# A change to a kernel

A Trainium2 kernel in raw Bass. Each change is traced through the code before it is run; then its result is given, and at the end why.

## The inputs

From the reference program:

~~~python
kernel_name = 'mk_conv_preact_d2_conv_nhwc256_9af07e'
~~~

The reference program's inputs, by name, type and shape:

~~~text
x: float32 [16, 112, 112, 256]
L0_conv_kernel: float32 [3, 3, 256, 1]
L1_conv_ca_w1: float32 [16, 256]
L1_conv_ca_w2: float32 [256, 16]
L1_conv_lsa_w: float32 [7, 7, 2, 1]
L1_conv_A: float32 [1, 16]
L1_conv_d_w: float32 [1, 1]
L1_conv_d_b: float32 [1]
L1_conv_B_w: float32 [16, 1]
L1_conv_B_b: float32 [16]
L1_conv_C_w: float32 [16, 1]
L1_conv_C_b: float32 [16]
L1_conv_bn_gamma: float32 [256]
L1_conv_bn_beta: float32 [256]
~~~

## The kernel

This version passes the check below. Parts that the changes do not touch are left out, as marked.

~~~python
import concourse.bass as bass
from concourse import mybir
from contextlib import ExitStack
def binary_conv_then_gated_ssm_block(
    nc: bass.Bass,
    x_d: bass.AP,
    conv_k_d: bass.AP,
    w1_d: bass.AP,
    w2_d: bass.AP,
    lsa_d: bass.AP,
    A_d: bass.AP,
    d_w_d: bass.AP,
# ... lines 13 to 20 left out
):
# ... lines 22 to 27 left out
    P = 128
    NB, H, W, C = x_d.shape
    HW = H * W
    NJ = C // P
    GS = C // 32
    RS = 16
    NS = H // RS
    SP = RS * W
    NT = SP // P
    TG = NT // 2
    TP = TG * P
    RT = TP // W
    HB = RT // 2 * W
    NTILE = NS * NJ * 2
# ... lines 42 to 48 left out
    NRED = w1_d.shape[2]
# ... lines 50 to 55 left out
    assert HB * 2 == TP and NT % 2 == 0 and NB % GI == 0
# ... lines 57 to 62 left out
    with ctx:
# ... lines 64 to 72 left out
        xm = [stage[:, 3 * SP + b * TP:3 * SP + (b + 1) * TP] for b in range(2)]
# ... lines 74 to 81 left out
        SQ = TP // 4
        srow = [hsum[:, SP // 2 + b * 2 * SQ:SP // 2 + (b + 1) * 2 * SQ].rearrange("p (a n) -> p a n", a=2)
                for b in range(2)]
        scratch = sb("scratch", [P, 4 * TP], fp16)
        packed, low_p = ([scratch[:, (2 * k + b) * TP:(2 * k + b + 1) * TP] for b in range(2)] for k in range(2))
# ... lines 87 to 91 left out
        groups = sb("groups", [P, P])
        over_c = sb("over_c", [P, 32])
        lowsum_p = sb("lowsum_p", [P, NJ, NS])
        ones3 = sb("ones3", [3, P], bf16)
        w1 = sb("w1", [P, NJ, NRED])
        w2 = sb("w2", [NRED, C])
        xsum_p = sb("xsum_p", [P, NJ, 2 * NS])
        x1max_p = sb("x1max_p", [P, NJ, 2 * NS])
        x1sq_p = sb("x1sq_p", [P, NJ, NS])
        xsum = sb("xsum", [P, NJ])
        mean0 = sb("mean0", [P, NJ])
        nmean0 = sb("nmean0", [P, NJ])
        st = sb("st", [P, 16, NJ])
        fc_in = sb("fc_in", [P, NJ, 2])
        hid2 = sb("hid2", [NRED, 2])
        hid = sb("hid", [NRED, 1])
        cur = sb("cur", [P, 2, NJ])
        gbias = sb("gbias", [P, NJ])
        par = sb("par", [P, NB, 2 * NJ])
        bnsum = sb("bnsum", [P, NB, 2 * NJ])
        pmax = sb("pmax", [P, 2 * NS, TG])
        gammas = sb("gammas", [P, NJ])
        betas = sb("betas", [P, NJ])
        psum = pb("psum", [P, 8 * 512])
        bank = [psum[:, b * 1024:(b + 1) * 1024] for b in range(4)]
# ... lines 117 to 127 stand in the diff
            return t[:, j, s * SP:(s + 1) * SP]
        NU = H2 // RT
        assert NU == NS and NTILE == 4 * NU and NU >= 4
        def unit_px(u, part):
            p0 = part * H2 * W + u * TP
            return p0, p0 + TP
        def unit_part(j, u, part):
            p0, p1 = unit_px(u, part)
            return xt[:, j, p0:p1]
        def unit(j, u):
            return xt[:, j, :].rearrange("p (a n) -> p a n", a=2)[:, :, u * TP:(u + 1) * TP]
        def banks(t, n):
            return t.rearrange("p (b n) -> p b n", n=512)[:, :, 0:n]
        class Steps:
            def __init__(self, eng, done, base):
                self.eng, self.done, self.base, self.n = eng, done, base, 0
            def __call__(self, ins):
                ins.then_inc(self.done, 1)
                self.n += 1
                self.eng.wait_ge(self.done, self.base + self.n)
        holds = sem("holds")
        def hold(eng, done, value):
            eng.wait_ge(done, value)
            eng.sem_inc(holds, 1)
        scol = sb("scol", [P, 6])
# ... lines 153 to 163 left out
        evacuated = sem("evacuated")
# ... lines 165 to 169 left out
        unpack_in = sem("unpack_in")
# ... lines 171 to 174 left out
        stored = [sem(f"stored{u}") for u in range(NU)]
        sums_made = sem("sums_made")
        st_made = sem("st_made")
        st_steps = sem("st_steps")
        var_made = sem("var_made")
        ln_made = sem("ln_made")
        rstd_made = sem("rstd_made")
        fc_in_made = sem("fc_in_made")
        hid_made = sem("hid_made")
        hid_in = sem("hid_in")
        gate_made = sem("gate_made")
        gexp_in = sem("gexp_in")
        gexp_made = sem("gexp_made")
        gate_in = sem("gate_in")
        g_in = [sem(f"g_in{b}") for b in range(4)]
        gated = sem("gated")
        maxed = sem("maxed")
        sum_out = [sem(f"sum_out{b}") for b in range(2)]
        max_turned = sem("max_turned")
        reduced = sem("reduced")
        summed = sem("summed")
        averaged = sem("averaged")
        feats_out = sem("feats_out")
        SIGN_STEPS = 2 * NJ + NJ * NU
        ST1, ST2, ST3, ST5, ST6 = 7, 6, 8, 1, 6
# ... lines 200 to 205 stand in the diff
            @block.sync
            def _(sp):
                def load_x(i, p):
                    p0, p1 = unit_px(p // 2, p % 2)
                    sp.dma_start(xin[p % 3], x_strips[i, p0:p1, :].rearrange("(p t) c -> p t c", t=TG)
                                 ).then_inc(x_in[p % 3], 16)
                def load_next_x(i, p):
                    sp.wait_ge(turned, i * NTILE + 2 * (p - 3) + 2)
                    load_x(i, p)
                def load_g(i, c):
                    sp.dma_start(xg[c % 4], x1_d[i, :, :, c * TP:(c + 1) * TP].rearrange("j c n -> c j n")
                                 ).then_inc(g_in[c % 4], 16)
                def load_next_g(i, c):
                    sp.wait_ge(maxed, i * NP + c - 3)
                    sp.wait_ge(summed, i * NP + c - 3)
                    load_g(i, c)
                def store(i, u):
                    sp.wait_ge(added, i * NTILE + 4 * (u + 1))
                    for part in range(2):
                        p0, p1 = unit_px(u, part)
                        sp.dma_start(x1_d[i, :, :, p0:p1].rearrange("j c n -> c j n"),
                                     xt[:, :, p0:p1]).then_inc(stored[u], 16)
                def sums_out(i, s):
                    sp.wait_ge(averaged, i * NP + 2 * s + 2)
                    sp.dma_start(feat_d[0, i, s * SP:(s + 1) * SP].rearrange("(a q n) -> q a n", a=2, q=4),
                                 srow[s % 2][0:P:32, :, :]).then_inc(sum_out[s % 2], 16)
                def max_out(i):
                    sp.wait_ge(reduced, i * NRED_STEPS + NRED_STEPS)
                    sp.dma_start(feat_d[1, i, :].rearrange("(s p t) -> p s t", s=2 * NS, p=P),
                                 pmax[:, :, :]).then_inc(feats_out, 16)
                for dst, src in ((kraw, conv_k_d), (w1, w1_d), (w2, w2_d), (gammas, gamma_d), (betas, beta_d)):
                    sp.dma_start(dst[:], src).then_inc(params_in, 16)
                for p in range(3):
                    load_x(0, p)
                for p in range(3, NP):
                    load_next_x(0, p)
                for src, col in ((A_d[0, :], 0), (B_w_d[:, 0], 1), (B_b_d, 2), (C_w_d[:, 0], 3), (C_b_d, 4)):
                    for i in range(GI):
                        sp.dma_start(scol[i * NST:(i + 1) * NST, col:col + 1],
                                     src.rearrange("(n o) -> n o", o=1)).then_inc(p2_params, 16)
                for src, col in ((d_w_d[0, :], 0), (d_b_d, 1)):
# ... lines 247 to 284 stand in the diff
                for u in range(NU):
                    sp.wait_ge(stored[u], 32 * NB)
                sp.wait_ge(feats_out, 16 * NB + 1)
                for b in range(2):
                    sp.wait_ge(sum_out[b], NB * 16 * turns(b, 2, NS) + 1)
            @block.gpsimd
            def _(pool):
                steps = Steps(pool, consts_made, 0)
                steps(nc.gpsimd.memset(ident[:, :], 0.0))
                steps(nc.gpsimd.affine_select(out=ident[:, :], in_=ident[:, :], compare_op=ALU.not_equal, fill=1.0,
                                              base=0, pattern=[[-1, P]], channel_multiplier=1))
                steps(nc.gpsimd.memset(groups[:, :], 1.0))
                view = groups[:, :].rearrange("p (g c) -> p g c", c=GS)
                steps(nc.gpsimd.affine_select(out=view, in_=view, compare_op=ALU.is_ge, fill=0.0,
                                              base=0, pattern=[[-GS, P // GS], [0, GS]], channel_multiplier=1))
                steps(nc.gpsimd.affine_select(out=view, in_=view, compare_op=ALU.is_ge, fill=0.0,
                                              base=GS - 1, pattern=[[GS, P // GS], [0, GS]], channel_multiplier=-1))
                steps(nc.gpsimd.memset(ones3[:, :], 1.0))
                steps(nc.gpsimd.memset(signs_raw[:, :], HALF))
                steps(nc.gpsimd.memset(over_c[:, :], 1.0 / C))
            @block.scalar
            def _(act):
                nc.scalar.preload_act_table_set("natural_log_exp_and_others")
                for b in range(2):
                    act.sem_inc(sum_out[b], 1)
                def evacuate(i, n, reuse):
                    u, part, j = n // 4, n // 2 % 2, n % 2
                    if reuse and n % 4 == 0:
                        act.wait_ge(stored[u], i * 32)
# ... lines 314 to 320 stand in the diff
                    u, j = divmod(k, NJ)
                    act.wait_ge(convolved, i * (NU * NJ) + k + 1)
                    if not (first and k < 2):
                        act.wait_ge(added, i * NTILE + 2 * k - 2)
                    nc.scalar.activation(packed[k % 2].rearrange("p (b n) -> p b n", b=2),
                                         banks(turn[k % 2], HB), ACT.Identity, bias=border[:, j:j + 1],
                                         accum_out=packsum_p[:, j, u:u + 1]).then_inc(unpack_in, 1)
                def square(i, u, j, first):
                    act.wait_ge(added, i * NTILE + 4 * (u + 1))
                    if not (first and u == 0 and j == 0):
                        act.wait_ge(squared, i * (NU * NJ) + u * NJ + j)
                    nc.scalar.activation(squares.rearrange("p (a n) -> p a n", a=2), unit(j, u),
                                         ACT.Square, bias=nmean0[:, j:j + 1],
                                         accum_out=x1sq_p[:, j, u:u + 1]).then_inc(squared, 1)
                def inverse_deviation(i):
                    act.wait_ge(var_made, i + 1)
                    nc.scalar.activation(st[:, 6, :], st[:, 5, :], ACT.Ln).then_inc(ln_made, 1)
                    act.wait_ge(ln_made, i + 1)
                    nc.scalar.activation(st[:, 7, :], st[:, 6, :], ACT.Exp, scale=-0.5).then_inc(rstd_made, 1)
                def hidden(i):
                    act.wait_ge(hid_made, i + 1)
                    nc.scalar.activation(hid2[:, :], hid_ps, ACT.Relu, accum_out=hid[:, 0:1]).then_inc(hid_in, 1)
                def gate_exp(i):
                    act.wait_ge(gexp_in, i + 1)
                    nc.scalar.activation(st[:, 12, :], st[:, 11, :], ACT.Exp).then_inc(gexp_made, 1)
                def apply_gate(i, c, resident=False):
                    b = c % 4
                    if c == 0:
                        act.wait_ge(gate_in, i + 1)
                    if resident and c >= 4:
                        act.wait_ge(maxed, i * NP + c - 3)
                        act.wait_ge(summed, i * NP + c - 3)
                    if not resident:
                        act.wait_ge(g_in[b], i * (16 * turns(b, 4, NP)) + 16 * (c // 4 + 1))
                    for j in range(NJ):
                        src = xt[:, j, c * TP:(c + 1) * TP] if resident else xg[b][:, j, :]
                        ins = nc.scalar.activation(xg[b][:, j, :], src, ACT.Identity, bias=gbias[:, j:j + 1],
                                                   scale=cur[:, 1, j:j + 1])
                    ins.then_inc(gated, 1)
                def average(i, c):
                    s, b = c // 2, c // 2 % 2
# ... lines 362 to 420 stand in the diff
                    apply_gate(NB - 1, c, True)
                    if c >= 1:
                        average(NB - 1, c - 1)
                average(NB - 1, NP - 1)
            @block.vector
            def _(dve):
                dve.wait_ge(params_in, 80)
                dve.wait_ge(consts_made, 8)
                steps = Steps(dve, taps_made, 0)
                steps(nc.vector.tensor_scalar(kval[:, :, :], kraw[:, :, :], 0.0, 4.0, ALU.is_ge, ALU.mult))
                steps(nc.vector.tensor_scalar(kval[:, :, :], kval[:, :, :], -2.0, None, ALU.add))
                steps(nc.vector.tensor_reduce(border[:, :], kval[:, :, :], AX, ALU.add))
                steps(nc.vector.tensor_scalar(border[:, :], border[:, :], -HALF, None, ALU.mult))
                for j in range(NJ):
                    for t in range(9):
                        steps(nc.vector.tensor_scalar(taps[:, j, t, :], ident[:, :], kval[:, j, t:t + 1], None, ALU.mult))
                def sums_of_x(i):
                    dve.wait_ge(evacuated, i * NTILE + NTILE)
                    nc.vector.tensor_reduce(xsum[:, :], xsum_p[:, :, :], AX, ALU.add).then_inc(xsum_made, 1)
                def mean_of_x(i):
                    steps = Steps(dve, mean_steps, i * 2)
                    dve.wait_ge(grp_made, i + 1)
                    steps(nc.vector.tensor_scalar(mean0[:, :], grp_ps, 1.0 / (GS * HW), None, ALU.mult))
                    steps(nc.vector.tensor_scalar(nmean0[:, :], mean0[:, :], -1.0, None, ALU.mult))
                def compare(dst, rows_of, j, op1, v):
# ... lines 446 to 465 left out
                def add_convolution(i, u, j):
                    k = 2 * u + j
                    b = k % 2
                    base = i * (3 * NU * NJ) + 3 * k
                    dve.wait_ge(unpack_in, i * (NU * NJ) + k + 1)
# ... lines 471 to 483 left out
                def image_sums(i):
                    steps = Steps(dve, st_steps, i * ST_STEPS)
                    dve.wait_ge(added, i * NTILE + NTILE)
# ... lines 487 to 489 left out
                    dve.wait_ge(unpack_steps, i * (3 * NU * NJ) + 3 * NU * NJ)
# ... lines 491 to 521 left out
                def gate_argument(i):
                    steps = Steps(dve, st_steps, i * ST_STEPS + ST1 + ST2 + ST3)
                    dve.wait_ge(gate_made, i + 1)
                    steps(nc.vector.tensor_scalar(st[:, 11, :], gate_ps, -1.0, 80.0, ALU.mult, ALU.min))
# ... lines 526 to 530 left out
                    steps(nc.vector.tensor_scalar(st[:, 13, :], st[:, 12, :], 1.0, None, ALU.add))
                    steps(nc.vector.reciprocal(st[:, 14, :], st[:, 13, :]))
                    steps(nc.vector.tensor_tensor(cur[:, 1, :], rs, st[:, 14, :], ALU.mult))
                    steps(nc.vector.tensor_scalar(cur[:, 0, :], m1, -1.0, None, ALU.mult))
                    steps(nc.vector.tensor_copy(par[:, bass.ds(i, 1), :],
                                                cur[:, :, :].rearrange("p (o a) j -> p o (a j)", o=1)))
                    steps(nc.vector.tensor_tensor(gbias[:, :], cur[:, 0, :], cur[:, 1, :], ALU.mult))
                    dve.sem_inc(gate_in, 1)
                    assert steps.n == ST6
                def max_halves(i, c):
                    dve.wait_ge(gated, i * NP + c + 1)
                    if c >= 2:
                        dve.wait_ge(max_turned, i * NRED_STEPS + 2 * (c - 1))
                    nc.vector.tensor_tensor(xm[c % 2], xg[c % 4][:, 0, :], xg[c % 4][:, 1, :], ALU.max
                                            ).then_inc(maxed, 1)
                def reduce_blocks(i, c):
                    if c == 0:
                        dve.wait_ge(feats_out, i * 16 + 1)
                    for q in range(2):
                        t0, t1 = 4 * q, min(4 * q + 4, TG)
                        dve.wait_ge(max_turned, i * NRED_STEPS + 2 * c + q + 1)
                        nc.vector.tensor_reduce(pmax[:, c, t0:t1],
                                                max_ps[q][:, 0:(t1 - t0) * P].rearrange("p (t c) -> p t c", c=P),
                                                AX, ALU.max).then_inc(reduced, 1)
                sums_of_x(0)
# ... lines 556 to 602 stand in the diff
                for c in range(NP):
                    if c + 1 < NP:
                        max_halves(NB - 1, c + 1)
                    reduce_blocks(NB - 1, c)
            @block.tensor
            def _(pe):
                pe.wait_ge(consts_made, 8)
                def turn_tile(i, n, first=False):
                    p, j = divmod(n, 2)
# ... lines 612 to 629 stand in the diff
                def hidden(i):
                    pe.wait_ge(fc_in_made, i + 1)
                    for j in range(NJ):
                        ins = nc.tensor.matmul(hid_ps, w1[:, j, :], fc_in[:, j, :], start=j == 0, stop=j == NJ - 1)
                    ins.then_inc(hid_made, 1)
                def gate(i):
                    pe.wait_ge(hid_in, i + 1)
                    for j in range(NJ):
                        ins = nc.tensor.matmul(gate_ps[:, j:j + 1], w2[:, j * P:(j + 1) * P], hid[:, :],
                                               start=True, stop=True)
                    ins.then_inc(gate_made, 1)
                def channel_sums(i, c):
# ... lines 642 to 648 stand in the diff
                def blocks_back(i, c):
                    pe.wait_ge(maxed, i * NP + c + 1)
                    for q in range(2):
                        if c >= 1:
                            pe.wait_ge(reduced, i * NRED_STEPS + 2 * c + q - 1)
                        for t in range(4 * q, min(4 * q + 4, TG)):
                            ins = nc.tensor.transpose(max_ps[q][:, (t - 4 * q) * P:(t - 4 * q + 1) * P],
                                                      xm[c % 2].rearrange("c (p t) -> c t p", t=TG)[:, t, :],
                                                      ident[:, :])
                        ins.then_inc(max_turned, 1)
                for n in range(NTILE):
# ... lines 660 to 676 stand in the diff
                                r = u * RT + b * (RT // 2) + dh
                                moving = signs[:, j, r:r + RT // 2, dw:dw + W]
# ... lines 679 to 732 stand in the diff
        def piece(k, n=SP, parts=P):
            return flat[0:parts, k * SP:k * SP + n]
        NQ = NB * NPQ
        assert NQ <= SP and NB * W <= SP
        pix = [piece(k, NQ) for k in range(5)]
        scan_in = [[piece(3 * b + k, TC) for k in range(3)] for b in range(2)]
        decay, bm, hs = ([piece(k + b, TC) for b in range(2)] for k in (6, 8, 10))
        cm = [stage[:, 3 * SP:4 * SP], hsum]
        yrow = [piece(12, TC, GI), piece(13, TC, GI)]
        carry = sb("carry", [P, 1])
        bands = stage[0:H, 0:KS * 2 * H].rearrange(
            "p (d k h) -> p d k h", d=KS, k=2)
        WQ = W + KS - 1
        fpad = [xc[k][0:H, :, :].rearrange("p j n -> p (j n)")[:, 0:NB * WQ].rearrange("p (b w) -> p b w", w=WQ)
                for k in range(2)]
        s_out, y_in = (signs_raw[0:H, 2 * k * SP:2 * (k + 1) * SP].bitcast(fp32)[:, 0:NB * W] for k in range(2))
        assert NB * WQ <= NJ * SP
        split = stage[0:H, SP:3 * SP].bitcast(bf16)[:, 0:3 * NB * W].rearrange(
            "p (k n) -> p k n", k=3)
        p2_consts = sem("p2_consts")
        feat_in = sem("feat_in")
        pads_made = sem("pads_made")
        conv_in = sem("conv_in")
        delta_steps = sem("delta_steps")
# ... lines 757 to 778 left out
        IB = max(1, 512 // W)
        NSB = -(-NB // IB)
        with nc.Block() as block:
# ... lines 782 to 785 left out
            def evac_y(act, n):
# ... lines 787 to 789 left out
                nc.scalar.activation(yrow[n % 2].rearrange("p (b n) -> p b n", b=4),
                                     y_ps, ACT.Identity).then_inc(y_evac, 1)
            @block.sync
            def _(sp):
# ... lines 794 to 804 left out
                for g in range(NGRP):
                    for c in range(NCH):
# ... lines 807 to 810 left out
                        for k, src in ((0, feat_d[0]), (1, ssm_d[0]), (2, ssm_d[1])):
                            rows = src[g * GI:(g + 1) * GI, c * TC:(c + 1) * TC].rearrange("i (o t) -> i o t", o=1)
# ... lines 813 to 827 left out
            def _(pool):
# ... lines 829 to 838 left out
                for n in range(NGRP * NCH):
# ... lines 840 to 843 left out
                    R = GI * NST
# ... lines 845 to 849 left out
            def _(act):
# ... lines 851 to 854 left out
                R = GI * NST
# ... lines 856 to 876 left out
            def _(dve):
# ... lines 878 to 899 left out
                for dh in range(KS):
                    for m in range(2 * KS):
                        dw, k = divmod(m, 2)
                        n, at = dh * 2 * KS + m, (dh * KS + dw) * 2 + k
                        if dh == 0:
                            ins = nc.vector.tensor_scalar(bands[:, dw, k, :], shifts[:, 0:H], lsa[:, at:at + 1],
                                                          None, ALU.mult)
                        else:
                            dve.wait_ge(band_steps, n - 2 * KS + 1)
                            ins = nc.vector.scalar_tensor_tensor(
                                bands[:, dw, k, :], shifts[:, dh:dh + H], lsa[:, at:at + 1], bands[:, dw, k, :],
                                ALU.mult, ALU.add)
                        ins.then_inc(band_steps, 1)
                R = GI * NST
# ... lines 914 to 937 left out
            def _(pe):
                def convolve(b):
                    k = min(IB, NB - b * IB)
                    out = s_bank[b // 2][0:H, (b % 2) * 512:(b % 2) * 512 + k * W]
                    for dw in range(KS):
                        for f in range(2):
                            last = nc.tensor.matmul(out, bands[:, dw, f, :], fpad[f][:, b * IB:b * IB + k, dw:dw + W],
                                                    start=dw == 0 and f == 0, stop=dw == KS - 1 and f == 1)
                    last.then_inc(s_made, 1)
                pe.wait_ge(band_steps, KS * 2 * KS)
                pe.wait_ge(conv_in, 16 * 2)
                R = GI * NST
                for n in range(NGRP * NCH):
# ... lines 951 to 953 left out
                    for q in range(4):
                        last = nc.tensor.matmul(y_ps[:, q, :], states[0:R, :],
                                                hs[n % 2][0:R, q * (TC // 4):(q + 1) * (TC // 4)],
                                                start=True, stop=True)
                    last.then_inc(y_made, 1)
# ... lines 959 to 971 left out
        def broadcast_gate(dst, s):
            for b in range(4):
                last = nc.tensor.matmul(dst[:, b, :], ones3[:, :],
                                        gate_rows[:, s * SP + b * BW:s * SP + (b + 1) * BW], start=True, stop=True)
            return last
# ... lines 977 to 995 left out
        with nc.Block() as block:
            @block.sync
            def _(sp):
                for s in range(NS):
                    load_slot(sp, arrived3, 0, s)
                def step(it, more):
                    for n in range(NN):
                        if n < NS or more:
                            sp.wait_ge(u_made3, it * (2 * NN) + 2 * (n + 1) + U3)
                            load_slot(sp, arrived3, it * 2 + n // NS + 1, n % NS)
                if NIT > 1:
                    with sp.Fori(0, NIT - 1) as it:
# ... lines 1008 to 1010 left out
            def _(pe):
                with pe.Fori(0, NIT) as it:
# ... lines 1013 to 1017 left out
            def _(act):
                act.sem_inc(squared3, Q3)
                with act.Fori(0, NIT) as it:
# ... lines 1021 to 1031 left out
            def _(dve):
                dve.sem_inc(u_made3, U3)
                with dve.Fori(0, NIT) as it:
# ... lines 1035 to 1096 left out
        with nc.Block() as block:
            @block.sync
            def _(sp):
                for s in range(NS):
                    sp.sem_inc(arrived4[s], 32)
                def step(it, more):
                    for n in range(NN):
                        h, s = divmod(n, NS)
                        sp.wait_ge(staged, it * (NN * TG) + (n + 1) * TG + E4)
                        sp.dma_start(out_strips[place(it, h), s * SP:(s + 1) * SP, :].rearrange("(p t) c -> p t c", t=NT),
                                     outs[n % 2][:, :, :]).then_inc(written[n % 2], 16)
                        if n < NS or more:
                            load_slot(sp, arrived4, place(it, h + 1), s)
                step(0, True)
                if NIT > 2:
                    with sp.Fori(1, NIT - 1) as it:
# ... lines 1113 to 1117 left out
            def _(pe):
# ... lines 1119 to 1125 left out
                def step(it, more):
                    for n in range(NN):
                        if n + 2 < NN or more:
                            spread(it, n + 2)
                        pe.wait_ge(x2_made, it * (2 * NN) + 2 * (n + 1) + X4)
                        for k in range(TG):
                            if k != 3:
                                pe.wait_ge(staged, it * (NN * TG) + n * TG + (k if k > 3 else k + 1))
                            for v in range(2):
                                for j in range(NJ):
                                    block_in = slots[n % NS][:, j, :].rearrange("c (p t) -> c t p", t=NT)[:, 2 * k + v, :]
                                    last = nc.tensor.transpose(
                                        out_ps[k % 4][:, v * C + j * P:v * C + (j + 1) * P], block_in, ident[:, :])
                            last.then_inc(turned4, 1)
                step(0, True)
                if NIT > 2:
                    with pe.Fori(1, NIT - 1) as it:
# ... lines 1143 to 1145 left out
            def _(act):
# ... lines 1147 to 1157 left out
                def step(it, more):
                    for n in range(NN):
                        if n + 1 < NN or more:
                            relu(it, n + 1)
                        act.wait_ge(written[n % 2], it * (16 * NS) + 16 * (n // 2) + W4)
                        for k in range(TG):
                            act.wait_ge(turned4, it * (NN * TG) + n * TG + k + 1)
                            nc.scalar.activation(outs[n % 2][:, 2 * k:2 * k + 2, :].rearrange("p t c -> p (t c)"),
                                                 out_ps[k % 4], ACT.Identity).then_inc(staged, 1)
                step(0, True)
                if NIT > 2:
                    with act.Fori(1, NIT - 1) as it:
# ... lines 1170 to 1172 left out
            def _(dve):
# ... lines 1174 to 1188 left out
                def step(it, more):
                    for n in range(NN):
                        if n + 1 < NN or more:
# ... lines 1192 to 1198 left out
                if NIT > 2:
                    with dve.Fori(1, NIT - 1) as it:
# ... lines 1201 to 1233 left out
~~~

## The check

Each version is built for the chip and then run in the instruction-level simulator with its race detector on. The run must end, and the outputs must be finite and agree with the reference within bounds. A version can fail by a data race, a semaphore race, a deadlock, NaN or inf, wrong values, a read of memory that it has not written, or a refusal by the build. The simulator fills memory that was never written with NaN and refuses most reads of bytes that still belong to an earlier tile.

## Change 1, to the kernel above

~~~diff
--- before.py
+++ after.py
@@ -117,11 +117,10 @@
         turn = bank[0:2]
         tile_ps = bank[2]
         max_ps = [bank[3][:, 0:512], bank[3][:, 512:1024]]
-        sum_ps = [turn[b][:, 0:SQ] for b in range(2)]
         grp_ps = tile_ps[:, 1008:1008 + NJ]
         st_ps = tile_ps[:, 1000:1000 + 2 * NJ]
-        hid_ps = max_ps[0][0:NRED, 144:146]
-        gate_ps = max_ps[0][:, 152:152 + NJ]
+        hid_ps = tile_ps[0:NRED, 960:962]
+        gate_ps = tile_ps[:, 980:980 + NJ]
         x_strips = x_d.rearrange("b h w c -> b (h w) c")
         out_strips = out_d.rearrange("b h w c -> b (h w) c")
         def strip(t, j, s):
@@ -200,6 +199,10 @@
         ST_STEPS = ST1 + ST2 + ST3 + ST5 + ST6
         NP = 2 * NU
         NRED_STEPS = 2 * NP
+        def sum_ps(c):
+            return (tile_ps if c >= 11 else turn[0 if c >= 9 else c % 2])[:, 0:SQ]
+        def turned_ps(n):
+            return turn[1] if n >= 4 * (NU - 2) and n % 2 else tile_ps
         def turns(b, ring, n):
             return (n + ring - 1 - b) // ring
         with nc.Block() as block:
@@ -247,38 +250,40 @@
                     sp.dma_start(dcol[:, col:col + 1],
                                  src.rearrange("(n o) -> n o", o=1).broadcast_to([P, 1])).then_inc(p2_params, 16)
                 sp.dma_start(lsa[:, :], lsa_d.broadcast_to([H, KS * KS * 2])).then_inc(lsa_in, 16)
-                def image(i, first, last):
-                    if not last:
+                def image(i):
+                    more, channels = i + 1 < NB, i >= 1
+                    if more:
                         sp.wait_ge(turned, i * NTILE + NTILE)
                         for p in range(3):
                             load_x(i + 1, p)
-                    if not first:
+                    if i >= 2:
+                        sums_out(i - 2, NS - 1)
+                        max_out(i - 2)
+                    if channels:
                         for u in range(NU):
                             sp.wait_ge(stored[u], i * 32)
                         for c in range(4):
                             load_g(i - 1, c)
                     for h in range(NP):
-                        if h % 2 and h >= 3:
+                        if h >= 2 and h % 2 == 0:
                             store(i, h // 2 - 1)
-                        if h >= 4 and not last:
+                        if h >= 4 and more:
                             load_next_x(i + 1, h - 1)
-                        if h >= 5 and not first:
+                        if h >= 5 and channels:
                             load_next_g(i - 1, h - 1)
-                        if h >= 6 and h % 2 == 0 and not first:
+                        if h >= 6 and h % 2 == 0 and channels:
                             sums_out(i - 1, (h - 6) // 2)
-                    if not first:
-                        load_next_g(i - 1, NP - 1)
-                    if not last:
+                    if more:
                         load_next_x(i + 1, NP - 1)
                     store(i, NU - 1)
-                    if not first:
-                        for s in range(4, NS):
-                            sums_out(i - 1, s)
-                        max_out(i - 1)
-                image(0, True, False)
-                with sp.Fori(1, NB - 1) as i:
-                    image(i, False, False)
-                image(NB - 1, False, True)
+                    if channels:
+                        load_next_g(i - 1, NP - 1)
+                        sums_out(i - 1, 4)
+                        sums_out(i - 1, 5)
+                for i in range(NB):
+                    image(i)
+                sums_out(NB - 2, NS - 1)
+                max_out(NB - 2)
                 for s in range(NS):
                     sums_out(NB - 1, s)
                 max_out(NB - 1)
@@ -314,7 +319,7 @@
                         act.wait_ge(squared, i * (NU * NJ) - NU * NJ + NJ * (u + 1))
                     act.wait_ge(turned, i * NTILE + n + 1)
                     dst = unit_part(j, u, part).rearrange("c (p t) -> c p t", t=TG)
-                    src = tile_ps[:, 0:TP].rearrange("c (t p) -> c p t", t=TG)
+                    src = turned_ps(n)[:, 0:TP].rearrange("c (t p) -> c p t", t=TG)
                     nc.scalar.activation(dst, src, ACT.Identity,
                                          accum_out=xsum_p[:, j, 2 * u + part:2 * u + part + 1]).then_inc(evacuated, 1)
                 def pack(i, k, first):
@@ -362,59 +367,55 @@
                     act.wait_ge(summed, i * NP + c + 1)
                     if c % 2 == 0:
                         act.wait_ge(sum_out[b], i * (16 * turns(b, 2, NS)) + 16 * (s // 2) + 1)
-                    nc.scalar.activation(srow[b][:, c % 2, :], sum_ps[c % 2], ACT.Identity).then_inc(averaged, 1)
+                    nc.scalar.activation(srow[b][:, c % 2, :], sum_ps(c), ACT.Identity).then_inc(averaged, 1)
                 for n in range(NTILE):
                     evacuate(0, n, False)
-                def image(i, first, last):
+                def image(i):
+                    first, more, channels = i == 0, i + 1 < NB, i >= 1
                     for h in range(NP):
                         u, j = divmod(h, NJ)
-                        if h >= 4 and not last:
+                        if h >= 4 and more:
                             evacuate(i + 1, 2 * (h - 4), True)
                         pack(i, h, first)
-                        if h >= 5 and not first:
+                        if h >= 5 and channels:
                             average(i - 1, h - 5)
-                        if h >= 4 and not last:
+                        if h >= 4 and more:
                             evacuate(i + 1, 2 * (h - 4) + 1, True)
+                        if h < 2 and i >= 2:
+                            average(i - 2, NP - 2 + h)
+                        if h == 0 and channels:
+                            hidden(i - 1)
                         if u >= 1:
                             square(i, u - 1, j, first)
-                        if h == 0 and not first:
-                            hidden(i - 1)
-                        if h == 1 and not first:
+                        if h == 1 and channels:
                             gate_exp(i - 1)
-                        if h >= 3 and not first:
+                        if h >= 3 and channels:
                             apply_gate(i - 1, h - 3)
                     def evacuate_next(n):
-                        if not last:
+                        if more:
                             evacuate(i + 1, 4 * (NU - 2) + n, True)
-                    def average_last(c):
-                        if not first:
-                            average(i - 1, c)
-                    def apply_gate_last(c):
-                        if not first:
-                            apply_gate(i - 1, c)
                     evacuate_next(0)
-                    average_last(9)
-                    apply_gate_last(11)
                     evacuate_next(1)
+                    if channels:
+                        average(i - 1, 9)
                     evacuate_next(2)
-                    average_last(10)
-                    apply_gate_last(12)
+                    evacuate_next(3)
+                    if channels:
+                        average(i - 1, 10)
                     for j in range(NJ):
                         square(i, NU - 1, j, first)
-                    evacuate_next(3)
-                    evacuate_next(4)
-                    average_last(11)
-                    apply_gate_last(13)
-                    evacuate_next(5)
-                    evacuate_next(6)
-                    average_last(12)
-                    evacuate_next(7)
-                    average_last(13)
+                    for n in range(4, 8):
+                        evacuate_next(n)
+                    if channels:
+                        apply_gate(i - 1, 11)
+                        average(i - 1, 11)
+                        apply_gate(i - 1, 12)
+                        apply_gate(i - 1, 13)
                     inverse_deviation(i)
-                image(0, True, False)
-                with act.Fori(1, NB - 1) as i:
-                    image(i, False, False)
-                image(NB - 1, False, True)
+                for i in range(NB):
+                    image(i)
+                average(NB - 2, NP - 2)
+                average(NB - 2, NP - 1)
                 hidden(NB - 1)
                 gate_exp(NB - 1)
                 for c in range(NP):
@@ -556,47 +557,44 @@
                 mean_of_x(0)
                 for h in range(4):
                     make_signs(0, h // 2, h % 2)
-                def image(i, first, last):
+                def channels_last(i, c):
+                    max_halves(i, c)
+                    reduce_blocks(i, c)
+                def image(i):
+                    more, channels = i + 1 < NB, i >= 1
                     for h in range(NP):
                         u, j = divmod(h, NJ)
                         if u + 2 < NU:
                             make_signs(i, u + 2, j)
-                        if h >= 4 and not first:
+                        if h >= 4 and channels:
                             max_halves(i - 1, h - 4)
-                        if h >= 5 and not first:
+                        if h >= 5 and channels:
                             reduce_blocks(i - 1, h - 5)
                         add_convolution(i, u, j)
-                        if h == 0 and not first:
+                        if h == 0 and channels:
                             gate_argument(i - 1)
-                        if h == 1 and not first:
+                        if h == 1 and channels:
                             image_gate(i - 1)
-                    if not first:
+                    if channels:
                         max_halves(i - 1, 10)
                         reduce_blocks(i - 1, 9)
-                        max_halves(i - 1, 11)
                         reduce_blocks(i - 1, 10)
                     image_sums(i)
-                    if not first:
-                        max_halves(i - 1, 12)
-                        reduce_blocks(i - 1, 11)
-                    if not last:
+                    if more:
                         sums_of_x(i + 1)
-                    if not first:
-                        max_halves(i - 1, 13)
-                        reduce_blocks(i - 1, 12)
-                    if not last:
                         mean_of_x(i + 1)
                         for h in range(4):
                             make_signs(i + 1, h // 2, h % 2)
                     image_variance(i)
-                    if not first:
-                        reduce_blocks(i - 1, 13)
+                    if channels:
+                        channels_last(i - 1, 11)
                     attention_inputs(i)
+                    if channels:
+                        channels_last(i - 1, 12)
+                        channels_last(i - 1, 13)
                 dve.sem_inc(feats_out, 1)
-                image(0, True, False)
-                with dve.Fori(1, NB - 1) as i:
-                    image(i, False, False)
-                image(NB - 1, False, True)
+                for i in range(NB):
+                    image(i)
                 gate_argument(NB - 1)
                 image_gate(NB - 1)
                 max_halves(NB - 1, 0)
@@ -612,18 +610,20 @@
                     b = p % 3
                     if j == 0:
                         pe.wait_ge(x_in[b], i * (16 * turns(b, 3, NP)) + 16 * (p // 3 + 1))
-                    if not first:
+                    if n > 4 * (NU - 2):
+                        pe.wait_ge(evacuated, i * NTILE + n - 1)
+                    elif not first:
                         pe.wait_ge(evacuated, i * NTILE + n)
                     for t in range(TG):
-                        ins = nc.tensor.transpose(tile_ps[:, t * P:(t + 1) * P],
+                        ins = nc.tensor.transpose(turned_ps(n)[:, t * P:(t + 1) * P],
                                                   xin[b][:, t, j * P:(j + 1) * P], ident[:, :])
                     ins.then_inc(turned, 1)
                 def group_sums(i):
                     pe.wait_ge(xsum_made, i + 1)
                     nc.tensor.matmul(grp_ps, groups[:, :], xsum[:, :], start=True, stop=True).then_inc(grp_made, 1)
-                def stat_sums(i, last):
+                def stat_sums(i, more):
                     pe.wait_ge(sums_made, i + 1)
-                    if not last:
+                    if more:
                         pe.wait_ge(xsum_made, i + 2)
                     nc.tensor.matmul(st_ps, groups[:, :], st[:, 0:2, :].rearrange("p a j -> p (a j)"),
                                      start=True, stop=True).then_inc(st_made, 1)
@@ -642,7 +642,7 @@
                     pe.wait_ge(gated, i * NP + c + 1)
                     for j in range(NJ):
                         for q in range(4):
-                            ins = nc.tensor.matmul(sum_ps[c % 2][32 * q:32 * (q + 1), :], over_c[:, :],
+                            ins = nc.tensor.matmul(sum_ps(c)[32 * q:32 * (q + 1), :], over_c[:, :],
                                                    xg[c % 4][:, j, q * SQ:(q + 1) * SQ],
                                                    start=j == 0, stop=j == NJ - 1)
                     ins.then_inc(summed, 1)
@@ -660,17 +660,26 @@
                     turn_tile(0, n, n == 0)
                 group_sums(0)
                 pe.wait_ge(taps_made, 4 + 9 * NJ)
-                def image(i, first, last):
+                def channels_late(i, c):
+                    pe.wait_ge(averaged, i * NP + c)
+                    channel_sums(i, c)
+                    blocks_back(i, c)
+                def image(i):
+                    first, more, channels = i == 0, i + 1 < NB, i >= 1
                     for h in range(NP):
                         u, j = divmod(h, NJ)
                         n = 2 * (h - 4)
                         pe.wait_ge(signs_made, i * NP + 2 * min(u + 1, NU - 1) + j + 1)
                         if not (first and h < 2):
                             pe.wait_ge(unpack_in, i * NP + h - 1)
-                        if h >= 6 and not first:
+                        if h == 0 and i >= 2:
+                            pe.wait_ge(averaged, (i - 2) * NP + 11)
+                        if h == 4 and i >= 2:
+                            pe.wait_ge(averaged, (i - 2) * NP + NP)
+                        if h >= 6 and channels:
                             pe.wait_ge(averaged, (i - 1) * NP + h - 5)
                         for t in range(9):
-                            if t == 5 and h >= 4 and not last:
+                            if t == 5 and h >= 4 and more:
                                 turn_tile(i + 1, n)
                             dh, dw = divmod(t, 3)
                             for b in range(2):
@@ -679,54 +688,50 @@
                                 ins = nc.tensor.matmul(turn[h % 2][:, b * 512:b * 512 + HB], taps[:, j, t, :],
                                                        moving, start=t == 0, stop=t == 8)
                         ins.then_inc(convolved, 1)
-                        if h == 0 and not first:
-                            hidden(i - 1)
-                        if h == 1 and not first:
-                            gate(i - 1)
-                        if h >= 5 and not first:
+                        if h == 0:
+                            if i >= 2:
+                                channels_late(i - 2, NP - 2)
+                            if channels:
+                                hidden(i - 1)
+                        if h == 1:
+                            if channels:
+                                gate(i - 1)
+                            if i >= 2:
+                                channels_late(i - 2, NP - 1)
+                        if h >= 5 and channels:
                             pe.wait_ge(unpack_in, i * NP + h)
                             channel_sums(i - 1, h - 5)
                             blocks_back(i - 1, h - 5)
-                        if h >= 4 and not last:
+                        if h >= 4 and more:
                             turn_tile(i + 1, n + 1)
                     def turn_next(n):
-                        if not last:
+                        if more:
                             turn_tile(i + 1, 4 * (NU - 2) + n)
-                    def channels_last(c):
-                        if not first:
-                            if c == 9:
-                                pe.wait_ge(unpack_in, i * NP + NP)
-                            else:
-                                pe.wait_ge(averaged, (i - 1) * NP + c - 1)
-                            channel_sums(i - 1, c)
-                            blocks_back(i - 1, c)
-                    turn_next(0)
-                    channels_last(9)
-                    turn_next(1)
+                    if channels or more:
+                        turn_next(0)
+                        pe.wait_ge(unpack_in, i * NP + NP)
+                        turn_next(1)
+                    if channels:
+                        channels_late(i - 1, 9)
                     turn_next(2)
-                    channels_last(10)
                     turn_next(3)
-                    turn_next(4)
-                    channels_last(11)
-                    turn_next(5)
-                    turn_next(6)
-                    channels_last(12)
-                    turn_next(7)
-                    stat_sums(i, last)
-                    if not last:
+                    if channels:
+                        channels_late(i - 1, 10)
+                    for n in range(4, 8):
+                        turn_next(n)
+                    stat_sums(i, more)
+                    if more:
                         group_sums(i + 1)
-                    channels_last(13)
-                    if not first:
-                        pe.wait_ge(averaged, i * NP)
-                image(0, True, False)
-                with pe.Fori(1, NB - 1) as i:
-                    image(i, False, False)
-                image(NB - 1, False, True)
+                    if channels:
+                        channels_late(i - 1, 11)
+                for i in range(NB):
+                    image(i)
+                channels_late(NB - 2, NP - 2)
+                channels_late(NB - 2, NP - 1)
                 hidden(NB - 1)
                 gate(NB - 1)
                 for c in range(NP):
-                    if c >= 2:
-                        pe.wait_ge(averaged, (NB - 1) * NP + c - 1)
+                    pe.wait_ge(averaged, (NB - 1) * NP + (c if c >= 9 else c - 1))
                     channel_sums(NB - 1, c)
                     blocks_back(NB - 1, c)
         flat = xt[:, :, :].rearrange("p j n -> p (j n)")
~~~

### Trace

1. The hunks in order.
 - PSUM names: `sum_ps` stops being a list; `hid_ps` and `gate_ps` move from `max_ps[0]` to `tile_ps` columns 960:962 and 980:982.
 - New `sum_ps(c)`: c 0..8 in `turn[c%2]`, 9 and 10 in `turn[0]`, 11..13 in `tile_ps`. New `turned_ps(n)`: odd tiles of the last two units go to `turn[1]`.
 - sync: `Fori` unrolled; stores move to even h; `sums_out(i-2, NS-1)` and `max_out(i-2)` open image i; `load_g` has no wait of its own.
 - scalar: `evacuate` and `average` take the new banks; averages 12 and 13 move one image on, to two images after their own; `apply_gate` 11..13 come late.
 - vector: `channels_last` for 11, 12, 13 around `attention_inputs`.
 - tensor: tile waits of n-1, `channels_late`, reordered tail, new final waits.

2. Sizes. c reaches 13, so `NP`=14, `NU`=7 and `NTILE`=28. H=7*16=112. `RT`=112/2/7=8 and `TP`=8W=128*TG; the two-part `max_ps` loop fits W=112, giving TG=7, TP=896, SQ=224, HB=448. PSUM banks of 2 KiB: `turn[0]` 0,1; `turn[1]` 2,3; `tile_ps` 4,5; `max_ps` 6,7. `sum_ps` at 0:224 of `tile_ps` is bank 4; hid, gate, st and grp are all in bank 5. Transposes cover 0:896, below 960, in 128-column blocks that straddle no bank.

3. Bank 5: can hid or gate meet another engine's access or lose data? `group_sums` follows `stat_sums`; the vector queue reads grp after `grp_made`, then st. `hidden(i-1)` waits `fc_in_made`, which follows those reads by name order (the lines of `attention_inputs` are left out). `gate` waits `hid_in`, so ACT has read hid. The gate read is in `gate_argument` at vector h=0. The next bank-5 write is tile 0 at PE h=4, t=5, where PE has waited `signs_made` i*14+7; sign 7 is made at vector h=2, after that read. `first_mm` clears only bits, by the Trainium skill's PSUM page, and the two hid matmuls are adjacent on PE. Closed.

4. Tile pair, n=20..27. n=20 uses `tile_ps` with `evacuated` i*28+20, since 20>20 is false. Before n=21, `unpack_in` i*14+14 shows pack 13 has left `turn[1]`; sum 7 there was averaged before conv 13 (`averaged` +8). n=21 waits 20; n=22 waits 21, so tile 20 has been read; n=23 waits 22, so tile 21 has been read. n=27 waits 26, covering 25. The initial loop is the same with fresh banks. ACT reads through the same `turned_ps(n)`. Closed.

5. Sums in `turn[0]`. c=8 is written at h=13; `channels_late(i-1,9)` waits `averaged`+9, so 8 is out, and pack 12 is covered by `unpack_in` 14. c=10 waits +10. The next image's conv 0 waits +11 (`h == 0 and i >= 2`). Conv 1 in `turn[1]` follows `stat_sums`, whose `xsum_made` wait means all 28 tiles were evacuated. That line closes it.

6. Sums in `tile_ps`. c=11 comes after the same `xsum_made`, so tile 26 is out. c=12 waits +12 and c=13 waits +13. The next tile in `tile_ps` is at h=4, and `pe.wait_ge(averaged, (i - 2) * NP + NP)` stands before it. On the last image no tiles are turned; older sums of `tile_ps` were waited for at h=4. Closed.

7. Deadlock in the tail of a middle image.
 - PE: 20, 21, ch 9, 22, 23, ch 10, 24..27, stat, group, ch 11.
 - ACT: evac 20, 21, average 9, evac 22, 23, average 10, squares, evac 24..27, gate 11, average 11, gates 12 and 13, deviation.
 - Ch 10 needs average 9, which precedes evac 22. Its max 10 waits `max_turned` 18, met at PE h=13.
 - Vector `reduce_blocks` 9 and 10 precede `image_sums`; PE reaches ch 10 without `sums_made`. Average 11 needs only `channel_sums(11)`, issued before the `maxed` wait of its `blocks_back`. Max 11 comes after `image_variance`; even if that waited for the deviation, ACT could reach it.
 No cycle.

8. Deadlock across images. Vector stops in `reduce_blocks(i-1,12)`, which needs PE in image i+1. PE h=0 needs signs (i+1)*14+3; four were made before `image_variance`. Ch 12 finds gated 13 and maxed 13 already reachable. `hidden(i)` finds `fc_in_made`, since `attention_inputs(i)` precedes max 12. h=1 needs sign 4, present. `gate(i)` waits `hid_in`; ACT runs pack 0, average 12, hidden, all fed. Ch 13 then gives `max_turned` 28, and vector goes on. ACT's average 13 precedes `gate_exp`; the latter needs `gate_argument`, after vector is released. Closed.

9. sync queue. h=2..12 even stores units 0..5; unit 6 comes after load x 13. Evacuating u=5 at n=20 needs `stored[5]`, issued at h=12, before `sums_out(i-1,3)`. Evacuating u=6 needs `store(i,6)`, behind x load 13, which waits turned 22 (n=21), issued without unit 6. Load g 12 waits counts 9, g 13 waits 10, both before ch 11. `sums_out(4)` needs averaged 10, `sums_out(5)` needs 12; neither stands before a load its producer needs. At image start `sums_out(i-2,6)` waits ACT h=1, while the g loads are needed only at h=3. No cycle.

10. Does unguarded `load_g(i-1,0..3)` overwrite `xg` still holding 10..13 of image i-2? Averaged 14 implies all sums were read; reduced 28 implies all maxima. Both waits stand just before, in `sums_out` and `max_out`. On the last pass the resident `apply_gate` follows average 13 of NB-2 and `gate_in`, which vector raises after `channels_last(NB-2,13)`. Closed.

11. `srow` and `sum_out`: s=6 of image m waits m*64+49, i.e. s=4 landed, issued the image before. The next image's s=0 waits (m+1)*64+1; `sums_out(m,6)` precedes it. One DMA per semaphore in flight, so the DMA page's warning about partial counts is met. `feats_out` similarly: `max_out(i-2)` lies before reduce 0 of i-1. Totals still match the closing waits.

12. `cur` and `gbias`: could `image_gate(i)` overwrite them before gates 12 and 13 of i-1? `max_halves(i-1,13)` waits `gated` 14, and vector reaches `image_gate(i)` later. `xm` is reused at c=0 only after reduce 13. `max_ps` at c=0: PE waits `maxed`, issued after reduce 13. Closed.

13. Final loop: c=0 waits (NB-1)*14-1, past all users of `turn[0]`; c=8 waits 7, so 6 is out; c=9..13 wait c, so the same-bank predecessor is out. ACT does gate c then average c-1, so PE's c finds average c-1 after gate c. No cycle. The unrolled i is a plain integer and legal in `bass.ds(i, 1)`.

14. Weighing. No fault was found in the printed lines. The riskiest new access is sum 12 or 13 in `tile_ps` beside the next image's tiles, closed by the h=4 wait on `averaged`. The uncertainty lies in omitted helper bodies, such as `make_signs` and `attention_inputs`. Forecast: it runs to the end with correct values.

Verdict before the run: it passes the check (chance of passing: 84 in 100).

### Result

The version passed the check. It also gave the right result on a Trainium2 chip.

## Why change 1 passed

A near version failed with a data race:

~~~text
PsumBankConflict: PSUM bank conflict (core 0): PE WRITE(psum) and the earlier Activation READ(psum) both use PSUM bank 0, partitions 0-31, and nothing orders them: the earlier instruction is Activation instruction #1619 and engine PE is only synchronized with Activation instructions through #1618.
Prior Instruction I-5557 : ACT Activation wait:S[sum_out0]>=993 out=[dt.float32@hsum_set+896:[[1792, 128], [1, 224]]] in=[dt.float32@psum_set:[[4096, 128], [1, 224]], 0, 1, 0] func=ActivationFunctionType.Identity  update:S[averaged]++1
[cut]
~~~

From that version to this one:

~~~diff
--- before.py
+++ after.py
@@ -732,5 +732,5 @@
                 gate(NB - 1)
                 for c in range(NP):
-                    pe.wait_ge(averaged, (NB - 1) * NP + (c if c >= 10 else c - 1))
+                    pe.wait_ge(averaged, (NB - 1) * NP + (c if c >= 9 else c - 1))
                     channel_sums(NB - 1, c)
                     blocks_back(NB - 1, c)
~~~

The easiest place to break is the last channel loop. `sum_ps(c)` alternates `turn[0]` and `turn[1]` for c 0 to 8, but puts c=8, 9 and 10 all in `turn[0]`. A lag of two is enough while the banks alternate. At c=9 the previous sum, c=8, sits in the same bank and must have been read first.

`(c if c >= 9 else c - 1)` makes c=9 wait for averages 0 to 8. The near version switched at 10, so c=9 waited for only eight averages, 0 to 7.

Its message fits exactly: the ACT read of 224 columns of bank 0 waits `sum_out0>=993`. For c=8, s=4 and b=0, so the wait is i*64+33, giving i=15. This is `average(NB - 1, 8)` with NB=16. PE, synchronized one instruction short, is likely the `channel_sums` matmul of c=9; the message does not print that instruction.

The rule comes from the message and the Trainium skill's PSUM page: two engines' accesses to one bank and quadrant must be ordered. Inside the image loop, `channels_late` waits for `averaged` up to c, which already orders 8 before 9.

The trace in hindsight. The forecast was right. Step 13 decided it: "c=9..13 wait c" is the exact point where the near version failed, though it gives c=9 only within a range. Steps 5 and 6 close the same reuse inside the image loop. Steps 3 and 7 leaned on left-out lines: the bodies of `attention_inputs` and `image_variance`. The geometry in step 2 was inferred; the message's 224 columns and offset 896 agree with it. The pass settles, for this run, the doubts about omitted helpers and about a deadlock across images; the chip run gave the right result too.

To carry over. When a change makes successive results stop alternating between PSUM banks, find the first index whose predecessor is in the same bank, and check that every loop, the final one included, waits for that predecessor's read from that index on.
